# A change to a kernel

A Trainium2 kernel in raw Bass. Each change is traced through the code before it is run; then its result is given, and at the end why.

## The inputs

From the reference program:

~~~python
kernel_name = 'mk_gnn_ffn_d2_gnn_r32_84ba40'
~~~

The reference program's inputs, by name, type and shape:

~~~text
x: float32 [3125, 256]
src: int32 [50000]
dst: int32 [50000]
edge_attr_3: float32 [50000, 3]
edge_weight: float32 [50000]
L0_gnn_weight: float32 [256, 256]
L0_gnn_learnable_diag: float32 [256]
L0_gnn_bias: float32 [256]
L0_ffn_gate_w: float32 [256, 16]
L0_ffn_gate_b: float32 [16]
L0_ffn_w1: float32 [16, 256, 512]
L0_ffn_b1: float32 [16, 512]
L0_ffn_w2: float32 [16, 512, 256]
L0_ffn_b2: float32 [16, 256]
L0_ffn_gamma: float32 [256]
L0_ffn_beta: float32 [256]
L1_gnn_W: float32 [256, 256]
L1_gnn_a_src: float32 [8, 32]
L1_gnn_a_dst: float32 [8, 32]
L1_gnn_edge_W: float32 [256, 3]
L1_gnn_edge_b: float32 [256]
L1_gnn_bias: float32 [256]
L1_ffn_W1: float32 [256, 1024]
L1_ffn_b1: float32 [1024]
L1_ffn_Wg: float32 [1024, 8]
L1_ffn_bg: float32 [8]
L1_ffn_Wd: float32 [8, 1024, 256]
L1_ffn_bd: float32 [8, 256]
~~~

## The kernel

This version passes the check below. Parts that the changes do not touch are left out, as marked.

~~~python
import concourse.bass as bass
from concourse import mybir
from concourse.alu_op_type import AluOpType as ALU
from contextlib import ExitStack, contextmanager
F32 = mybir.dt.float32
I32 = mybir.dt.int32
BF16 = mybir.dt.bfloat16
ACT = mybir.ActivationFunctionType
AX = mybir.AxisListType.X
P = 128
N = 3125
C = 256
KC = C // P
NT = (N + P - 1) // P
NPAD = NT * P
E = 50000
EP, EJ = 125, 400
G = 4
GE = G * P
NG = (E + NT * (GE - 1)) // GE
H, D = 8, 32
# ... lines 22 to 26 left out
EPS = 1e-5
# ... lines 28 to 34 stand in the diff
BIG = 2.0 ** 100
class Chain:
    def __init__(self, eng, sem):
        self.eng, self.sem, self.base, self.n = eng, sem, 0, 0
# ... lines 39 to 42 left out
    def turn(self, i, per):
        self.start, self.per = (self.base + self.n if not hasattr(self, "start") else self.start), per
        self.base, self.n = self.start + i * per, 0
    def end(self, turns):
        assert self.n == self.per, (self.n, self.per)
        self.base, self.n = self.start + turns * self.per, 0
        del self.start
class Pool_:
    def __init__(self, nc, ctx, tag):
        self.nc, self.ctx, self.tag = nc, ctx, tag
    def sb(self, name, shape, dt=F32):
        return self.ctx.enter_context(self.nc.sbuf_tensor(f"{self.tag}_{name}", shape, dt))
    def ps(self, name, shape, dt=F32):
        return self.ctx.enter_context(self.nc.psum_tensor(f"{self.tag}_{name}", shape, dt))
    def sem(self, name):
        sem = self.nc.alloc_semaphore(f"{self.tag}_{name}")
# ... lines 59 to 65 left out
def bc(ap, at, n):
    shape = list(ap.shape)
    ap = ap.unsqueeze(at)
    return ap.broadcast_to(shape[:at] + [n] + shape[at:])
# ... lines 70 to 78 left out
    ip = cst["ip"]
# ... lines 80 to 92 left out
            link(nc.vector.tensor_scalar(cst["ident"][:], cst["iota"][:], ip[:, 0:1], None, ALU.is_equal))
            link(nc.vector.tensor_copy(cst["identb"][:], cst["ident"][:]))
            link(nc.vector.memset(cst["ones"][:], 1.0))
def edge_keys(nc, a, A, cst, ek, rec1, unsorted, dump, x, s_x):
# ... lines 97 to 103 left out
    with nc.Block() as block:
# ... lines 105 to 138 left out
        def _(act):
            S = nc.scalar
            act.wait_ge(s_in, 64)
            S.copy(rec1[:EP, :, 0], src[:EP]).then_inc(s_rec, 1)
            S.copy(rec1[:EP, :, 1], dst[:EP]).then_inc(s_rec, 1)
            S.copy(rec1[:EP, :, 2:5], attr[:EP]).then_inc(s_rec, 1)
            S.copy(rec1[:EP, :, 6], w[:EP]).then_inc(s_rec, 1)
            act.wait_ge(s_rec, 4)
        @block.tensor
# ... lines 148 to 187 stand in the diff
    fill, zero = a.sb("fill", [P, G, 8]), a.sb("zero", [P, G, RW])
    below_ps, total_ps = a.ps("below", [P, 512]), [a.ps(f"total{k}", [P, 512]) for k in range(2)]
    wn, enc, encb, rest = a.sb("wn", [P, KC, 3]), a.sb("enc", [4, C]), a.sb("encb", [4, 3, C], BF16), a.sb("rest", [4, C])
    turned, row_ps = a.ps("turned", [P, 512]), [a.ps(f"row{k}", [P, 512]) for k in range(2)]
    s_chain, s_count, s_sums, s_fill, s_tail, s_rec = (a.sem(m) for m in ("chain", "count", "sums", "fill", "tail", "rec"))
    s_edge, s_over, s_act, s_std, s_wide, s_row, s_seen = (
# ... lines 194 to 196 left out
    with nc.Block() as block:
# ... lines 198 to 234 left out
        def _(dve):
            link, V = Chain(dve, s_chain), nc.vector
            of = [ek[k][:EP] for k in range(2)]
            link(V.tensor_tensor(mask[:EP], bc(of[0], 1, K), bc(cst["iota"][:EP, 0:K], 2, EJ), ALU.is_equal))
# ... lines 239 to 248 left out
            link(V.tensor_copy(w["total"][:], total_ps[0][:, 0:K]))
            link(V.tensor_tensor_scan(first[:], w["total"][:], w["total"][:], 0.0, ALU.add, ALU.max))
            link(V.tensor_tensor(first[:], first[:], w["total"][:], ALU.subtract))
# ... lines 252 to 256 left out
            link(V.tensor_reduce(posf[:EP], seen[:EP].rearrange("p k j -> p j k"), AX, ALU.add))
            V.tensor_copy(rec1[:EP, :, 7], posf[:EP]).then_inc(s_rec, 1)
            dve.wait_ge(s_over, K)
# ... lines 260 to 272 stand in the diff
        def _(pe):
            pe.wait_ge(s_wn, 16)
            for o in range(KC):
                last = nc.tensor.transpose(turned[0:3, o * P:(o + 1) * P], wn[:, o, :], cst["ident"][:])
# ... lines 277 to 279 left out
            nc.tensor.matmul(total_ps[0][:, 0:K], cst["ones"][:EP, :], count[:EP, 0, :], start=True, stop=True).then_inc(s_sums, 1)
            pe.wait_ge(s_count, 2)
# ... lines 282 to 289 stand in the diff
            sp.wait_ge(s_fill, 3)
            sp.dma_start(tab1[E:E + GE].rearrange("(p q) r -> p (q r)", p=P),
# ... lines 292 to 306 left out
def order_edges(nc, a, cst, rec, table, mask, seen, unsorted):
# ... lines 308 to 311 left out
    before, count, total, base = (a.sb(m, [P, NT]) for m in ("before", "count", "total", "base"))
    posf = a.sb("posf", [P, EJ])
    ix = [a.sb(f"ix{s}", [P, B], I32) for s in range(2)]
    rw = [a.sb(f"rw{s}", [P, B, 8]) for s in range(2)]
    below_ps, total_ps = a.ps("below_ps", [P, 512]), a.ps("total_ps", [P, 512])
    s_chain, s_count, s_sums, s_back, s_begin = (a.sem(m) for m in ("chain", "count", "sums", "back", "begin"))
    s_full, s_free = [a.sem(f"full{s}") for s in range(2)], [a.sem(f"free{s}") for s in range(2)]
    with nc.Block() as block:
# ... lines 320 to 331 left out
                    link(V.tensor_tensor(m, bc(digit[:EP], 1, K), bc(cst["iota"][:EP, 0:K], 2, EJ), ALU.is_equal))
# ... lines 333 to 364 left out
                    nc.tensor.matmul(total_ps[:, 0:K], cst["ones"][:EP, :], count[:EP, 0:K], start=True, stop=True).then_inc(s_sums, 1)
# ... lines 366 to 380 left out
        def _(sp):
            with guarded(sp, only_if):
                for d in range(len(digits)):
                    for s in range(2):
                        sp.wait_ge(s_free[s], (d + 1) * turns * 16 * B)
                    if d + 1 < len(digits):
                        sp.dma_start(rec[:EP], table[0:E].rearrange("(p j) r -> p j r", p=EP)).then_inc(s_back, 16)
                        sp.wait_ge(s_back, 16 * (d + 1))
# ... lines 389 to 399 stand in the diff
    spot = a.sb("spot", [P, 2])
# ... lines 401 to 403 left out
    p_m = [a.ps(f"p_m{s}", [P, G, C]) for s in range(2)]
    p_line, p_end = a.ps("p_line", [P, 2 * G * P], BF16), a.ps("p_end", [P, 512])
    p_cnt = p_end[:, P:P + BC]
    (s_chain, s_ix, s_hot, s_turned, s_hott, s_eth, s_mm, s_rw, s_id, s_go, s_fields, s_rcb, s_rct, s_place, s_prep,
     s_line, s_seg, s_back, s_isend, s_cnt, s_penn, s_clear, s_lines) = (a.sem(m) for m in (
         "chain", "ix", "hot", "turned", "hott", "eth", "mm", "rw", "id", "go", "fields", "rcb", "rct", "place", "prep",
         "line", "seg", "back", "isend", "cnt", "penn", "clear", "lines"))
    s_tile, s_free = [a.sem(f"tile{s}") for s in range(8)], [a.sem(f"free{s}") for s in range(RS)]
# ... lines 412 to 418 stand in the diff
    with nc.Block() as block:
# ... lines 420 to 430 stand in the diff
            def store_seg(t):
                w = len(groups(t)) * G * H8
                sp.wait_ge(s_seg, t + 1)
# ... lines 434 to 441 stand in the diff
                    store_seg(g // BG)
                if g % 6 == 5 and g // 6 < E0:
                    e = g // 6
                    sp.dma_start(wts["w1"][:, e], A["L0_ffn_w1"][e].rearrange("(k p) f -> p k f", p=P)).then_inc(s_w1, 16)
# ... lines 446 to 452 stand in the diff
        def _(dve):
            link, V = Chain(dve, s_chain), nc.vector
# ... lines 455 to 464 stand in the diff
                part, spare = low[:, 0:len(gs)], dump[:, 0:len(gs)]
                link(V.tensor_tensor(part, pos, spare, ALU.subtract))
                link(V.tensor_tensor(part, part, real, ALU.mult))
                V.tensor_tensor(ix[:, at, :], part, spare, ALU.add).then_inc(s_ix, 1)
            def attributes(t):
                gs, f = groups(t), fields[t % 2]
# ... lines 471 to 488 left out
                V.tensor_tensor(et[g % ES][:, 0:G * P].rearrange("p (q d) -> p q d", q=G), bc(cst["iota"][:], 1, G),
                                bc(rows[:, g, :, 1], 2, P), ALU.is_equal).then_inc(s_hot, 1)
# ... lines 491 to 513 left out
            link(V.tensor_scalar(spot[:, 0:1], cst["ip"][:], float(ZROW), None, ALU.add))
            link(V.tensor_scalar(spot[:, 1:2], spot[:, 0:1], -1.0, None, ALU.mult))
            records(0)
# ... lines 517 to 525 stand in the diff
                messages(g)
                if g % BG == 2 and t + 1 < NB:
# ... lines 528 to 534 stand in the diff
            T = nc.tensor
            def turn(g):
                t, k, to = g // BG, g % BG, p_hot[g % 2]
# ... lines 538 to 541 left out
                T.transpose(to[:, G * P:(G + 1) * P], rcb[t % 2][:, k * G:(k + 1) * G, :].rearrange("p q f -> p (q f)"),
                            cst["identb"][:]).then_inc(s_rct, 1)
                for q in range(G):
# ... lines 545 to 557 stand in the diff
                pe.wait_ge(s_prep, t + 1)
                if t:
                    pe.wait_ge(s_lines, t)
                T.transpose(p_line[0:w, 0:P], prep[:].rearrange("p c h -> p (c h)")[:, 0:w], cst["identb"][:]).then_inc(s_line, 1)
# ... lines 562 to 567 left out
            def count(t):
                gs = groups(t)
                pe.wait_ge(s_isend, t + 1)
                for g in gs:
                    for q in range(G):
                        c = (g - gs[0]) * G + q
                        last = T.matmul(p_cnt[:, c:c + 1], et[g % ES][:, q * P:(q + 1) * P], isend[:, c * H8:c * H8 + 1],
                                        start=True, stop=True)
# ... lines 576 to 591 stand in the diff
            S = nc.scalar
            def copy_turned(g):
# ... lines 594 to 596 left out
                S.copy(hott[g % 2][:].rearrange("p q d -> p (q d)"), p_hot[g % 2][:, 0:G * P]).then_inc(s_hott, 1)
# ... lines 598 to 613 left out
            def ids(g):
# ... lines 615 to 625 left out
            def copy_ends(t):
# ... lines 627 to 630 left out
                S.copy(isend[:, 0:w], p_end[:, 0:w]).then_inc(s_isend, 1)
# ... lines 632 to 650 stand in the diff
                pool.sem_inc(s_go, 1)
                for q in range(G):
                    nc.gpsimd.indirect_dma_start(
# ... lines 654 to 660 stand in the diff
    hot = [a.sb(f"hot{s}", [P, G, P]) for s in range(2)]
    low = [a.sb(f"low{s}", [P, G]) for s in range(2)]
    part = [a.ps(f"part{s}", [P, 512]) for s in range(2)]
    s_chain, s_hot, s_mm, s_took, s_bias = (a.sem(m) for m in ("chain", "hot", "mm", "took", "bias"))
    s_rows = [a.sem(f"rows{s}") for s in range(RS)]
    with nc.Block() as block:
# ... lines 667 to 680 left out
        def _(dve):
# ... lines 682 to 687 left out
                V.tensor_tensor(hot[g % 2][:], bc(cst["iota"][:], 1, G), bc(low[g % 2][:], 2, P),
                                ALU.is_equal).then_inc(s_hot, 1)
            def take(g):
                b = dve.value_load(gb[0:1, g:g + 1], min_val=0, max_val=NT - 1)
                to = agg[:, bass.ds(b, 1), :].rearrange("p a c -> p (a c)")
# ... lines 693 to 714 left out
HW = H * (D + 1)
HR = C + H
HN = C + H
# ... lines 718 to 749 left out
    def __init__(self, a, tag, per=None):
        self.per = per or TB
# ... lines 752 to 759 left out
        at = self.of(c)
# ... lines 761 to 769 left out
        at = self.of(c)
# ... lines 771 to 773 left out
        at = self.of(c)
# ... lines 775 to 779 left out
    two = range(2)
# ... lines 781 to 787 left out
    s_store = [a.sem(f"store{s}") for s in two]
# ... lines 789 to 912 left out
        top = [a.sb(f"top{r}", [P, NT]) for r in range(ranks)]
# ... lines 914 to 919 left out
                link(V.tensor_scalar(rev[:], cst["iota"][:, 0:K], -1.0, float(K), ALU.mult, ALU.add))
# ... lines 921 to 928 left out
                        link(V.tensor_tensor(eq[:], bc(cst["iota"][:, 0:K], 1, NT), bc(key, 2, K), ALU.is_equal))
# ... lines 930 to 946 left out
def route(nc, a, cst, keys, ranks, K, S, experts, gather_at, scatter_at, first_load=None):
    J = ranks * NT
    mask, room = a.sb("mask", [P, K, J], BF16), a.sb("room", [P, K * max(J, S)])
    seen = room[:, 0:K * J].rearrange("p (k j) -> p k j", j=J)
    cmp = room[0:1, 0:S * K].rearrange("p (s k) -> p s k", k=K)
    before, count, groups, ends, base = (a.sb(m, [P, K]) for m in ("before", "count", "groups", "ends", "base"))
    ti, posf, posi, part = a.sb("ti", [P, K], I32), a.sb("posf", [P, J]), a.sb("posi", [P, J], I32), a.sb("part", [P, J], I32)
# ... lines 954 to 956 left out
    JP = 5
    PARTS = J // JP
    hot, code = ([a.sb(f"{m}{s}", shape, BF16) for s in range(2)] for m, shape in (("hot", [P, JP, P]), ("code", [P, JP, 3, S])))
    at, late = a.sb("at", [P, S]), a.sb("late", [P, S])
    below_ps, total_ps, p_code = a.ps("below", [P, 512]), a.ps("total", [P, 512]), a.ps("p_code", [P, 512])
# ... lines 962 to 976 left out
            link(V.tensor_tensor(mask[:], bc(keys[:], 1, K), bc(cst["iota"][:, 0:K], 2, J), ALU.is_equal))
# ... lines 978 to 1004 left out
                link(V.tensor_tensor(to[:, :, 0, :], bc(cst["iota"][:, 0:S], 1, JP), bc(slot[:, js], 2, S), ALU.is_equal))
                link(V.tensor_tensor(to[:, :, 1, :], to[:, :, 0, :], bc(column[:, js], 2, S), ALU.mult))
                link(V.tensor_scalar(to[:, :, 2, :], to[:, :, 0, :], cst["ip"][:, 0:1], None, ALU.mult))
                V.tensor_tensor(hot[i % 2][:], bc(cst["iota"][:], 1, JP), bc(lane[:, js], 2, P), ALU.is_equal).then_inc(s_hot, 1)
            link(V.tensor_tensor(cmp, bc(cst["iota"][0:1, 0:S], 2, K), bc(ends[0:1], 1, S), ALU.is_ge))
# ... lines 1010 to 1025 left out
            nc.tensor.matmul(total_ps[:, 0:K], cst["ones"][:], count[:], start=True, stop=True).then_inc(s_sums, 1)
# ... lines 1027 to 1032 left out
def run_experts(nc, a, cst, tiles, count, experts, gather_at, scatter_at, rows_table, w1, b1t, FC, w2, b2, func, ytable,
                ready):
    RS = 3
    two, slots = range(2), range(RS)
# ... lines 1037 to 1177 left out
    two = range(2)
# ... lines 1179 to 1420 left out
def hidden1(nc, a, cst, A, x, acc, n, ntab, front):
    w1, w2, b1t, b2b, logits, s_w2 = (front[m] for m in ("w1", "w2", "b1t", "b2b", "logits", "s_w2"))
    two = range(2)
    HS = 4
# ... lines 1425 to 1429 left out
    p_h = [a.ps(f"p_h{s}", [P, 512]) for s in range(HS)]
# ... lines 1431 to 1434 left out
    s_store = a.sem("store")
# ... lines 1436 to 1564 left out
def split(link, V, parts, rest, src):
# ... lines 1566 to 1569 left out
    link(V.tensor_copy(parts[2], rest))
def attention(nc, a, cst, etab, segtab, ewz, ix1, penn, gb, nbucket, hparts, hdram, acc):
# ... lines 1572 to 1579 stand in the diff
    rows = a.sb("rows", [P, RS, G, HR])
    enc = [a.sb(f"enc{s}", [P, G, C]) for s in two]
# ... lines 1582 to 1588 stand in the diff
    msg = [a.sb(f"msg{s}", [P, G, HW]) for s in two]
    p_h = a.ps("p_h", [P, G, C])
    p_z = a.ps("p_z", [P, G, C])
    p_acc = [a.ps(f"p_acc{s}", [P, 512]) for s in two]
    p_adst = a.ps("p_adst", [P, 512])
    p_top = a.ps("p_top", [P, 512])
    p_line, p_back, a_top, a_edge = (p_top[:, k * P:(k + 1) * P] for k in range(4))
    (s_z, s_enc, s_h, s_prod, s_red, s_adst, s_al, s_line, s_chain, s_rb, s_back, s_backc, s_top, s_new, s_fall, s_edge,
     s_dif, s_ex, s_msg, s_wide, s_acc, s_go, s_weight, s_kept, s_total, s_faded) = (a.sem(m) for m in (
         "z", "enc", "h", "prod", "red", "adst", "al", "line", "chain", "rb", "back", "backc", "top", "new", "fall", "edge",
# ... lines 1599 to 1605 stand in the diff
        return hz[g % SE][:, (G + q) * P:(G + q + 1) * P]
# ... lines 1607 to 1613 stand in the diff
                    if t >= 2:
                        sp.wait_ge(s_rb, t - 1)
                    sp.dma_start(seg[t % 2][0:w], segtab[t, 0:w]).then_inc(s_seg[t % 2], 16)
                if g >= SE:
                    sp.wait_ge(s_wide, g - SE + 1)
                    sp.wait_ge(s_edge, (g - SE) // BG + 1)
# ... lines 1620 to 1626 stand in the diff
                for q in range(G):
                    nc.gpsimd.indirect_dma_start(
                        rows[:, g % RS, q, :], None, hdram,
                        bass.IndirectOffsetOnAxis(ap=ix1[:, g, q:q + 1], axis=0)).then_inc(s_rows[g % RS], 16)
        @block.tensor
        def _(pe):
            T = nc.tensor
            def encoders(g):
# ... lines 1635 to 1637 left out
                for i in range(G // 2):
                    last = T.matmul(p_z[:, 2 * i:2 * i + 2, :], hz[g % SE][:, 2 * G * P:ET], ewz[:, 2 * i:2 * i + 2, :],
# ... lines 1640 to 1662 stand in the diff
                w = len(groups(t)) * G * H
                pe.wait_ge(s_al, t + 1)
                T.transpose(p_line[0:w, 0:P], al[t % 2][:].rearrange("p c h -> p (c h)")[:, 0:w],
                            cst["ident"][:]).then_inc(s_line, 1)
            def tops(t):
# ... lines 1668 to 1677 left out
            def edge_tops(t):
                pe.wait_ge(s_new, t + 1)
# ... lines 1680 to 1720 stand in the diff
        def _(act):
# ... lines 1722 to 1727 left out
            def weights(g):
                t, j = g // BG, g % BG
# ... lines 1730 to 1742 stand in the diff
                act.wait_ge(s_back, t + 1)
                S.copy(back[:, 0:w], p_back[:, 0:w]).then_inc(s_backc, 1)
# ... lines 1745 to 1791 stand in the diff
                dve.wait_ge(s_enc, g + 1)
                V.tensor_tensor(e[:], e[:], p_h[:], ALU.mult).then_inc(s_prod, 1)
                dve.wait_ge(s_prod, g + 1)
                V.tensor_reduce(al[t % 2][:, j * G:(j + 1) * G, :].rearrange("p q h -> p (q h)"),
                                e[:].rearrange("p q (h d) -> p (q h) d", h=H), AX, ALU.add).then_inc(s_red, 1)
            def alphas(t):
                gs = groups(t)
                w, at = len(gs) * G, slice(gs[0] % RS, gs[0] % RS + len(gs))
                to = al[t % 2][:, 0:w]
# ... lines 1801 to 1807 left out
            def segments(t):
# ... lines 1809 to 1812 left out
# ... lines 1813 to 1825 stand in the diff
# ... lines 1826 to 1831 left out
            def messages(g):
# ... lines 1833 to 1839 stand in the diff
            def fade(t):
                dve.wait_ge(s_fall, t + 1)
                if t:
# ... lines 1843 to 1854 stand in the diff
                if j == 1 and 0 < t <= NB:
# ... lines 1856 to 1866 stand in the diff
    with ExitStack() as ctx:
        top = Pool_(nc, ctx, "top")
        cst = {n: top.sb(n, [P, P]) for n in ("iota", "lower", "ident", "ones")}
# ... lines 1870 to 1890 stand in the diff
# ... lines 1891 to 1960 left out
~~~

## The check

Each version is built for the chip and then run in the instruction-level simulator with its race detector on. The run must end, and the outputs must be finite and agree with the reference within bounds. A version can fail by a data race, a semaphore race, a deadlock, NaN or inf, wrong values, a read of memory that it has not written, or a refusal by the build. The simulator fills memory that was never written with NaN and refuses most reads of bytes that still belong to an earlier tile. The race detector takes semaphore waits and drains, with what follows from them, as order. Queue order serves between TensorE's matmuls and transposes, except in the row-tile case below; on another engine it does not order a compute instruction's write after an earlier compute instruction's read, whatever the distance. It also counts as data races, when nothing orders them, two engines on one PSUM bank and 32-partition quadrant, reads included; two matmuls from different row tiles of one tiling mode into one bank and quadrant; and two Pool instructions in which different Q7 cores both read or both write the same 16 partitions, the cores being counted from each operand's start partition. A wait on an engine's compute instruction covers its earlier compute instructions. Most reads of SBUF or PSUM bytes last written under another tensor's name are refused, padding included.

## Change 1, to the kernel above

~~~diff
--- before.py
+++ after.py
@@ -28,7 +28,11 @@
 RW = C + 4
 DUMP = E + GE
 BG = 4
-NB = (NG + BG - 1) // BG
+U = 2
+UE = GE // U
+NS = ((E + NT * (UE - 1)) // UE + U - 1) // U
+BU = BG * U
+NB = (NS + BG - 1) // BG
 BC = BG * G
 ET = 2 * G * P + P
 ZROW = NPAD
@@ -148,40 +152,48 @@
         def _(pe):
             pe.wait_ge(s_falls, 1)
             nc.tensor.matmul(falls_ps[0:1, 0:1], cst["ones"][:EP, 0:1], falls[:EP], start=True, stop=True).then_inc(s_sum, 1)
-def window_columns(link, V, cst, total_ps, w, wide):
-    K = NT
-    total, ti, groups, ends, base, cmp, at, start = (
-        w[m] for m in ("total", "ti", "groups", "ends", "base", "cmp", "at", "start"))
-    ip = cst["ip"][:, 0:1]
+def window_columns(link, V, cst, total_ps, w, wide, parts):
+    K, per = NT, GE // parts
+    total, ti, groups, ends, base, cmp, at, start, turn = (
+        w[m] for m in ("total", "ti", "groups", "ends", "base", "cmp", "at", "start", "turn"))
     link(V.tensor_copy(total[:], total_ps[:, 0:K]))
-    link(V.tensor_scalar(ti[:], total[:], float(GE - 1), None, ALU.add))
-    link(V.tensor_scalar(ti[:], ti[:], GE.bit_length() - 1, None, ALU.arith_shift_right))
+    link(V.tensor_scalar(ti[:], total[:], float(per - 1), None, ALU.add))
+    link(V.tensor_scalar(ti[:], ti[:], per.bit_length() - 1, None, ALU.arith_shift_right))
     link(V.tensor_copy(groups[:], ti[:]))
     link(V.tensor_tensor_scan(ends[:], groups[:], groups[:], 0.0, ALU.add, ALU.max))
     link(V.tensor_tensor_scan(base[:], total[:], total[:], 0.0, ALU.add, ALU.max))
     link(V.tensor_tensor(base[:], base[:], total[:], ALU.subtract))
     link(V.tensor_tensor(groups[:], ends[:], groups[:], ALU.subtract))
-    link(V.scalar_tensor_tensor(base[:], groups[:], -float(GE), base[:], ALU.mult, ALU.add))
-    link(V.tensor_scalar(cmp[:], ends[:], ip, None, ALU.is_le))
-    link(V.tensor_reduce(at[:], cmp[:], AX, ALU.add))
-    link(V.tensor_scalar(at[:], at[:], float(K - 1), None, ALU.min))
-    link(V.tensor_scalar(cmp[:], cst["iota"][:, 0:K], at[:, 0:1], None, ALU.is_equal))
-    link(V.tensor_tensor(cmp[:], cmp[:], base[:], ALU.mult))
-    link(V.tensor_reduce(start[:], cmp[:], AX, ALU.add))
-    link(V.scalar_tensor_tensor(start[:], ip, float(GE), start[:], ALU.mult, ALU.add))
-    link(V.tensor_scalar(wide[:, 0, :], cst["ones"][:], at[:, 0:1], None, ALU.mult))
-    return V.tensor_scalar(wide[:, 1, :], cst["ones"][:], start[:, 0:1], None, ALU.mult)
-def window_rows(link, V, row_ps, bucket, starti, gb):
-    link(V.tensor_copy(gb, row_ps[0:1, 0:NG]))
-    link(V.tensor_scalar(starti, row_ps[0:1, P:P + NG], float(E), None, ALU.min))
-    link(V.tensor_scalar(bucket[:], row_ps[:, 0:NG], -float(P), None, ALU.mult))
+    link(V.scalar_tensor_tensor(base[:], groups[:], -float(per), base[:], ALU.mult, ALU.add))
+    for h in range(parts):
+        link(V.tensor_scalar(turn[:], cst["ip"][:], float(parts), float(h), ALU.mult, ALU.add))
+        link(V.tensor_scalar(cmp[:], ends[:], turn[:, 0:1], None, ALU.is_le))
+        link(V.tensor_reduce(at[:], cmp[:], AX, ALU.add))
+        link(V.tensor_scalar(at[:], at[:], float(K - 1), None, ALU.min))
+        link(V.tensor_scalar(cmp[:], cst["iota"][:, 0:K], at[:, 0:1], None, ALU.is_equal))
+        link(V.tensor_tensor(cmp[:], cmp[:], base[:], ALU.mult))
+        link(V.tensor_reduce(start[:], cmp[:], AX, ALU.add))
+        link(V.scalar_tensor_tensor(start[:], turn[:], float(per), start[:], ALU.mult, ALU.add))
+        link(V.tensor_scalar(wide[:, 2 * h, :], cst["ones"][:], at[:, 0:1], None, ALU.mult))
+        last = V.tensor_scalar(wide[:, 2 * h + 1, :], cst["ones"][:], start[:, 0:1], None, ALU.mult)
+        if h + 1 < parts:
+            link(last)
+    return last
+def window_rows(link, V, row_ps, bucket, starti, gb, parts):
+    n = bucket.shape[-1] // parts
+    for h in range(parts):
+        at, to = slice(2 * h * P, 2 * h * P + n), slice(h * n, (h + 1) * n)
+        link(V.tensor_copy(gb[0:1, to], row_ps[0:1, at]))
+        link(V.tensor_scalar(starti[:, to], row_ps[32:33, (2 * h + 1) * P:(2 * h + 1) * P + n], float(E), None, ALU.min))
+        link(V.tensor_scalar(bucket[:, to], row_ps[:, at], -float(P), None, ALU.mult))
 def plan_edges(nc, a, A, cst, ek, rec1, tab1, mtab, mask, seen, buckets, starts, gbs, ewz, x, s_x, mean, scale):
     K = NT
     count, before = a.sb("count", [P, 2, K]), a.sb("before", [P, K])
     posf = a.sb("posf", [P, EJ])
     w = {m: a.sb(m, [P, K], I32 if m == "ti" else F32) for m in ("total", "ti", "groups", "ends", "base")}
-    w["cmp"], w["at"], w["start"] = a.sb("cmp", [P, K]), a.sb("at", [P, 1]), a.sb("start", [P, 1])
-    wide = [a.sb(f"wide{k}", [P, 2, P]) for k in range(2)]
+    w["cmp"], w["at"], w["start"], w["turn"] = a.sb("cmp", [P, K]), a.sb("at", [P, 1]), a.sb("start", [P, 1]), a.sb("turn", [P, 1])
+    parts, slots = (1, U), (NG, NS)
+    wide = [a.sb(f"wide{k}", [P, 2 * parts[k], P]) for k in range(2)]
     edge, over, counted, junk = a.sb("edge", [P, K]), a.sb("over", [P, K + 1]), a.sb("counted", [P, EJ]), a.sb("junk", [P, C])
     square, eps = a.sb("square", [P, NT]), a.sb("eps", [P, 1])
     first = a.sb("first", [P, K])
@@ -260,13 +272,13 @@
             link(V.memset(over[:EP, K:K + 1], -float(EJ)))
             link(V.tensor_tensor(count[:EP, 1, :], over[:EP, 0:K], over[:EP, 1:K + 1], ALU.subtract))
             V.tensor_scalar(count[:EP, 1, :], count[:EP, 1, :], 0.5, None, ALU.mult).then_inc(s_count, 1)
-            window_columns(link, V, cst, total_ps[0], w, wide[0]).then_inc(s_wide, 1)
+            window_columns(link, V, cst, total_ps[0], w, wide[0], parts[0]).then_inc(s_wide, 1)
             dve.wait_ge(s_sums, 2)
             dve.wait_ge(s_wide, 1)
-            window_columns(link, V, cst, total_ps[1], w, wide[1]).then_inc(s_wide, 1)
+            window_columns(link, V, cst, total_ps[1], w, wide[1], parts[1]).then_inc(s_wide, 1)
             for k in range(2):
                 dve.wait_ge(s_row, k + 1)
-                window_rows(link, V, row_ps[k], buckets[k], starts[k][:], gbs[k][:])
+                window_rows(link, V, row_ps[k], buckets[k][:], starts[k], gbs[k][0:1, :], parts[k])
             dve.wait_ge(s_std, 1)
             link(V.reciprocal(scale[:], scale[:]))
         @block.tensor
@@ -282,8 +294,9 @@
             nc.tensor.matmul(total_ps[1][:, 0:K], cst["ones"][:EP, :], count[:EP, 1, :], start=True, stop=True).then_inc(s_sums, 1)
             for k in range(2):
                 pe.wait_ge(s_wide, k + 1)
-                for m in range(2):
-                    last = nc.tensor.transpose(row_ps[k][:, m * P:m * P + NG], wide[k][0:NG, m, :], cst["ident"][0:NG, 0:NG])
+                n = slots[k]
+                for m in range(2 * parts[k]):
+                    last = nc.tensor.transpose(row_ps[k][:, m * P:m * P + n], wide[k][0:n, m, :], cst["ident"][0:n, 0:n])
                 last.then_inc(s_row, 1)
         @block.sync
         def _(sp):
@@ -389,11 +402,11 @@
 def message_rows(nc, a, A, cst, n, tab1, starti, nbucket, gb, dump, mtab, etab, segtab, ix1, penn, wts, s_w1, s_wts):
     H8 = H
     RS, ES = 4, 8
-    sorted1 = a.sb("sorted1", [P, NG, G * 8])
+    sorted1 = a.sb("sorted1", [P, NS, G * 8])
     et = [a.sb(f"et{s}", [P, ET], BF16) for s in range(ES)]
     hott = [a.sb(f"hott{s}", [P, G, P]) for s in range(2)]
     rw = [a.sb(f"rw{s}", [P, G, RW]) for s in range(RS)]
-    ix, low = a.sb("ix", [P, NG, G], I32), a.sb("low", [P, BG, G])
+    ix, low = a.sb("ix", [P, NS, G], I32), a.sb("low", [P, BG, G])
     fields, left = [a.sb(f"fields{s}", [P, BC, PF], BF16) for s in range(2)], a.sb("left", [P, BC, 3])
     rcb = [a.sb(f"rcb{s}", [P, BC, 32], BF16) for s in range(2)]
     prep = a.sb("prep", [P, BC, H8], BF16)
@@ -412,7 +425,7 @@
     s_store, s_segst = [a.sem(f"store{s}") for s in range(ES)], [a.sem(f"segst{s}") for s in range(2)]
     rows = sorted1[:].rearrange("p g (q r) -> p g q r", r=8)
     def groups(t):
-        return range(t * BG, min(t * BG + BG, NG))
+        return range(t * BG, min(t * BG + BG, NS))
     def flat(t):
         at = groups(t)
         return sorted1[:, at[0]:at[-1] + 1, :].rearrange("p g (q r) -> p (g q) r", r=8)
@@ -420,11 +433,12 @@
         @block.sync
         def _(sp):
             def load(g):
-                at = sp.value_load(starti[0:1, g:g + 1], min_val=0, max_val=E)
                 if g >= 8:
-                    sp.wait_ge(s_tile[g % 8], 16 * (g // 8))
-                sp.dma_start(sorted1[:, g, :], tab1[bass.ds(at, GE), :].rearrange("(p q) r -> p (q r)",
-                                                                                 p=P)).then_inc(s_tile[g % 8], 16)
+                    sp.wait_ge(s_tile[g % 8], 16 * U * (g // 8))
+                for h in range(U):
+                    at = sp.value_load(starti[0:1, h * NS + g:h * NS + g + 1], min_val=0, max_val=E)
+                    sp.dma_start(sorted1[:, g, h * G // U * 8:(h + 1) * G // U * 8],
+                                 tab1[bass.ds(at, UE), :].rearrange("(p q) r -> p (q r)", p=P)).then_inc(s_tile[g % 8], 16)
             def store(g):
                 sp.wait_ge(s_eth, g + 1)
                 sp.dma_start(etab[g], et[g % ES][:]).then_inc(s_store[g % ES], 16)
@@ -434,8 +448,8 @@
                 sp.dma_start(segtab[t, 0:w], seg[t % 2][0:w]).then_inc(s_segst[t % 2], 16)
             for g in range(12):
                 load(g)
-            for g in range(NG):
-                if g + 12 < NG:
+            for g in range(NS):
+                if g + 12 < NS:
                     load(g + 12)
                 store(g)
                 if g % BG == 3:
@@ -446,7 +460,7 @@
             small_weights(sp, A, wts, s_wts)
             store_seg(NB - 1)
             for k in range(ES):
-                sp.wait_ge(s_store[k], 16 * ((NG - k + ES - 1) // ES))
+                sp.wait_ge(s_store[k], 16 * ((NS - k + ES - 1) // ES))
             for k in range(2):
                 sp.wait_ge(s_segst[k], 16 * ((NB - k + 1) // 2))
         @block.vector
@@ -455,10 +469,12 @@
             def records(t):
                 gs = groups(t)
                 for g in gs:
-                    dve.wait_ge(s_tile[g % 8], 16 * (g // 8 + 1))
+                    dve.wait_ge(s_tile[g % 8], 16 * U * (g // 8 + 1))
                 at = slice(gs[0], gs[-1] + 1)
                 place, real, pos = rows[:, at, :, 1], rows[:, at, :, 5], rows[:, at, :, 7]
-                V.tensor_tensor(place, place, bc(nbucket[:, at], 2, G), ALU.add).then_inc(s_place, 1)
+                halves = place.rearrange("p g (h q) -> p g h q", h=U)
+                moved = nbucket[:].rearrange("p (h g) -> p g h", h=U)[:, at]
+                V.tensor_tensor(halves, halves, bc(moved, 3, G // U), ALU.add).then_inc(s_place, 1)
                 dve.wait_ge(s_place, t + 1)
                 link(V.scalar_tensor_tensor(real, place, 0.0, real, ALU.is_ge, ALU.mult))
                 link(V.scalar_tensor_tensor(real, place, float(P), real, ALU.is_lt, ALU.mult))
@@ -517,9 +533,9 @@
             attributes(0)
             hots(0)
             hots(1)
-            for g in range(NG):
+            for g in range(NS):
                 t = g // BG
-                if g + 2 < NG:
+                if g + 2 < NS:
                     if (g + 2) % BG == 0:
                         records(t + 1)
                     hots(g + 2)
@@ -528,7 +544,7 @@
                     attributes(t + 1)
                 if g % BG == 1:
                     segments(t)
-                if g % BG == 3 or g == NG - 1:
+                if g % BG == 3 or g == NS - 1:
                     counts(t)
         @block.tensor
         def _(pe):
@@ -545,13 +561,15 @@
                     last = T.transpose(to[:, q * P:(q + 1) * P], et[g % ES][:, q * P:(q + 1) * P], cst["identb"][:])
                 last.then_inc(s_turned, 1)
             def products(g):
-                b = pe.value_load(gb[0:1, g:g + 1], min_val=0, max_val=NT - 1)
-                node = n[:, bass.ds(b, 1), :].rearrange("p a c -> p (a c)")
+                nodes = []
+                for h in range(U):
+                    b = pe.value_load(gb[0:1, h * NS + g:h * NS + g + 1], min_val=0, max_val=NT - 1)
+                    nodes.append(n[:, bass.ds(b, 1), :].rearrange("p a c -> p (a c)"))
                 pe.wait_ge(s_hott, g + 1)
                 if g >= 2:
                     pe.wait_ge(s_rw, g - 1)
                 for q in range(G):
-                    last = T.matmul(p_m[g % 2][:, q, :], hott[g % 2][:, q, :], node, start=True, stop=True)
+                    last = T.matmul(p_m[g % 2][:, q, :], hott[g % 2][:, q, :], nodes[q * U // G], start=True, stop=True)
                 last.then_inc(s_mm, 1)
             def turn_places(t):
                 w = len(groups(t)) * G * H8
@@ -576,16 +594,16 @@
                 last.then_inc(s_cnt, 1)
             turn(0)
             turn(1)
-            for g in range(NG):
+            for g in range(NS):
                 t = g // BG
                 products(g)
-                if g + 2 < NG:
+                if g + 2 < NS:
                     turn(g + 2)
                 if g % BG == 0:
                     turn_places(t)
                 if g % BG == 1:
                     turn_ends(t)
-                if g % BG == 3 or g == NG - 1:
+                if g % BG == 3 or g == NS - 1:
                     count(t)
         @block.scalar
         def _(act):
@@ -632,19 +650,19 @@
             replicate(0)
             copy_turned(0)
             copy_turned(1)
-            for g in range(NG):
+            for g in range(NS):
                 ids(g)
-                if (g + 2) % BG == 0 and g + 2 < NG:
+                if (g + 2) % BG == 0 and g + 2 < NS:
                     replicate((g + 2) // BG)
-                if g + 2 < NG:
+                if g + 2 < NS:
                     copy_turned(g + 2)
                 if g % BG == 0:
                     copy_places(g // BG)
-                if g % BG == 2 or (g == NG - 1 and g % BG < 2):
+                if g % BG == 2 or (g == NS - 1 and g % BG < 2):
                     copy_ends(g // BG)
         @block.gpsimd
         def _(pool):
-            for g in range(NG):
+            for g in range(NS):
                 pool.wait_ge(s_ix, g // BG + 1)
                 pool.wait_ge(s_id, g + 1)
                 pool.wait_ge(s_rw, g + 1)
@@ -654,7 +672,7 @@
                         mtab, bass.IndirectOffsetOnAxis(ap=ix[:, g, q:q + 1], axis=0),
                         rw[g % RS][:, q, :], None).then_inc(s_free[g % RS], 16)
             for s in range(RS):
-                pool.wait_ge(s_free[s], 16 * G * ((NG - s + RS - 1) // RS))
+                pool.wait_ge(s_free[s], 16 * G * ((NS - s + RS - 1) // RS))
 def message_sums(nc, a, cst, mtab, starti, nbucket, gb, agg, x, wts, s_wts):
     RS = 6
     rows = [a.sb(f"rows{s}", [P, G, RW]) for s in range(RS)]
@@ -1572,8 +1590,8 @@
     RS, SE = 12, 10
     two = range(2)
     LAG = 7
-    apart = a.sb("apart", [P, NB, BG, BG + 1], BF16)
-    tops, spread = a.sb("tops", [P, BG + 1, H], BF16), a.sb("spread", [P, BG, H, BG + 1])
+    ids, other = a.sb("ids", [P, U * NS + 1]), a.sb("other", [P, BU, BU + 1], BF16)
+    tops, spread = a.sb("tops", [P, BU + 1, H], BF16), a.sb("spread", [P, BU, H, BU + 1], BF16)
     hz = [a.sb(f"hz{s}", [P, ET], BF16) for s in range(SE)]
     seg = [a.sb(f"seg{s}", [P, 2, P], BF16) for s in two]
     hot = [a.sb(f"hot{s}", [P, G, P]) for s in two]
@@ -1582,7 +1600,7 @@
     al = [a.sb(f"al{s}", [P, BC, H]) for s in two]
     run, back = a.sb("run", [P, P]), a.sb("back", [P, P], BF16)
     cand = a.sb("cand", [P, BC, H])
-    ntop = [a.sb(f"ntop{s}", [P, BG, H], BF16) for s in two]
+    ntop = [a.sb(f"ntop{s}", [P, BU, H], BF16) for s in two]
     fall = [a.sb(f"fall{s}", [P, H]) for s in two]
     total, faded = a.sb("total", [P, HW]), a.sb("faded", [P, HW])
     ex = [a.sb(f"ex{s}", [P, BC, H]) for s in two]
@@ -1599,7 +1617,7 @@
          "dif", "ex", "msg", "wide", "acc", "go", "weight", "kept", "total", "faded"))
     s_rows, s_hz, s_seg = ([a.sem(f"{m}{s}") for s in range(k)] for m, k in (("rows", RS), ("hz", SE), ("seg", 2)))
     def groups(t):
-        return range(t * BG, min(t * BG + BG, NG))
+        return range(t * BG, min(t * BG + BG, NS))
     def hot_of(g, q):
         return hz[g % SE][:, q * P:(q + 1) * P]
     def hott_of(g, q):
@@ -1607,7 +1625,7 @@
     with nc.Block() as block:
         @block.sync
         def _(sp):
-            for g in range(NG):
+            for g in range(NS):
                 t = g // BG
                 if g % BG == 0:
                     w = len(groups(t)) * G * H
@@ -1620,7 +1638,7 @@
                 sp.dma_start(hz[g % SE][:], etab[g]).then_inc(s_hz[g % SE], 16)
         @block.gpsimd
         def _(pool):
-            for g in range(NG):
+            for g in range(NS):
                 if g >= RS:
                     pool.wait_ge(s_msg, g - RS + 1)
                     pool.sem_inc(s_go, 1)
@@ -1640,23 +1658,25 @@
                                     start=True, stop=True)
                 last.then_inc(s_z, 1)
             def destinations(g):
-                b = pe.value_load(gb[0:1, g:g + 1], min_val=0, max_val=NT - 1)
-                node = hparts[:, bass.ds(b, 1), :, :].rearrange("p a k c -> p (a k) c")
+                nodes = []
+                for h in range(U):
+                    b = pe.value_load(gb[0:1, h * NS + g:h * NS + g + 1], min_val=0, max_val=NT - 1)
+                    nodes.append(hparts[:, bass.ds(b, 1), :, :].rearrange("p a k c -> p (a k) c"))
+                    held[U * g + h] = b
                 if g:
                     pe.wait_ge(s_prod, g)
                 for q in range(G):
                     for k in range(3):
-                        last = T.matmul(p_h[:, q, :], hott_of(g, q), node[:, k, H:HN], start=(k == 0), stop=(k == 2))
+                        last = T.matmul(p_h[:, q, :], hott_of(g, q), nodes[q * U // G][:, k, H:HN], start=(k == 0), stop=(k == 2))
                 last.then_inc(s_h, 1)
-                held[g] = b
-                return node
-            def offsets(g, node):
+                return nodes
+            def offsets(g, nodes):
                 if g >= BG:
                     pe.wait_ge(s_al, g // BG)
                 for q in range(G):
                     c = g % BG * G + q
                     for k in range(3):
-                        last = T.matmul(p_adst[:, c * H:(c + 1) * H], hott_of(g, q), node[:, k, 0:H],
+                        last = T.matmul(p_adst[:, c * H:(c + 1) * H], hott_of(g, q), nodes[q * U // G][:, k, 0:H],
                                         start=(k == 0), stop=(k == 2))
                 last.then_inc(s_adst, 1)
             def line(t):
@@ -1680,41 +1700,46 @@
                 for g in groups(t):
                     for q in range(G):
                         c = g % BG * G + q
-                        last = T.matmul(a_edge[:, c * H:(c + 1) * H], hott_of(g, q), ntop[t % 2][:, g % BG, :],
+                        last = T.matmul(a_edge[:, c * H:(c + 1) * H], hott_of(g, q), ntop[t % 2][:, g % BG * U + q * U // G, :],
                                         start=True, stop=True)
                 last.then_inc(s_edge, 1)
-            def sums(g, b):
-                t, j = g // BG, g % BG
+            def sums(g):
                 pe.wait_ge(s_msg, g + 1)
                 pe.wait_ge(s_wide, g + 1)
                 pe.wait_ge(s_weight, g + 1)
-                if g >= 2:
-                    pe.wait_ge(s_kept, g - 1)
+                if g:
+                    pe.wait_ge(s_kept, U * g)
                 for q in range(G):
-                    T.matmul(p_acc[g % 2][:, 0:HW], hot[g % 2][:, q, :], msg[g % 2][:, q, :], start=(q == 0), stop=False)
-                if j == 0:
-                    pe.wait_ge(s_faded, t + 1)
-                    past = faded[:]
+                    T.matmul(p_acc[q * U // G][:, 0:HW], hot[g % 2][:, q, :], msg[g % 2][:, q, :],
+                             start=(q * U % G == 0), stop=False)
+                past(U * g)
+            def past(u):
+                if u % BU == 0:
+                    pe.wait_ge(s_faded, u // BU + 1)
+                    old = faded[:]
                 else:
-                    pe.wait_ge(s_kept, g)
-                    past = acc[:, bass.ds(b, 1), :].rearrange("p a c -> p (a c)")
-                T.matmul(p_acc[g % 2][:, 0:HW], cst["ident"][:], past, start=False, stop=True).then_inc(s_acc, 1)
+                    pe.wait_ge(s_kept, u)
+                    old = acc[:, bass.ds(held.pop(u), 1), :].rearrange("p a c -> p (a c)")
+                T.matmul(p_acc[u % U][:, 0:HW], cst["ident"][:], old, start=False, stop=True).then_inc(s_acc, 1)
             held = {}
             encoders(0)
-            node = destinations(0)
-            for s in range(NG + LAG + 3):
+            nodes = destinations(0)
+            for s in range(NS + LAG + 3):
                 t, j = s // BG, s % BG
                 if j == 0 and 0 < t <= NB:
                     line(t - 1)
-                if s < NG:
-                    offsets(s, node)
-                if s + 1 < NG:
+                if s < NS:
+                    offsets(s, nodes)
+                if s + 1 < NS:
                     encoders(s + 1)
-                    node = destinations(s + 1)
+                if 0 <= s - LAG - 1 < NS:
+                    past(U * (s - LAG - 1) + 1)
+                if s + 1 < NS:
+                    nodes = destinations(s + 1)
                 if j == 0 and 0 < t <= NB:
                     tops(t - 1)
-                if 0 <= s - LAG < NG:
-                    sums(s - LAG, held.pop(s - LAG))
+                if 0 <= s - LAG < NS:
+                    sums(s - LAG)
                 if j == 1 and 0 < t <= NB:
                     edge_tops(t - 1)
         @block.scalar
@@ -1730,13 +1755,13 @@
                 if j == 0:
                     act.wait_ge(s_ex, t + 1)
                 if g >= 2:
-                    act.wait_ge(s_acc, g - 1)
+                    act.wait_ge(s_acc, U * (g - 2) + 1)
                 S.copy(msg[g % 2][:].rearrange("p q (h d) -> p q h d", d=D + 1)[:, :, :, D:D + 1],
                        ex[t % 2][:, j * G:(j + 1) * G, :].unsqueeze(3)).then_inc(s_weight, 1)
             def widen(g):
                 act.wait_ge(s_hz[g % SE], 16 * (g // SE + 1))
                 if g >= 2:
-                    act.wait_ge(s_acc, g - 1)
+                    act.wait_ge(s_acc, U * (g - 2) + 1)
                 S.copy(hot[g % 2][:], hz[g % SE][:, 0:G * P].rearrange("p (q d) -> p q d", q=G)).then_inc(s_wide, 1)
             def copy_back(t):
                 w = len(groups(t)) * G * H
@@ -1745,47 +1770,45 @@
             def falls(t):
                 act.wait_ge(s_new, t + 1)
                 S.activation(fall[t % 2][:], fall[t % 2][:], ACT.Exp).then_inc(s_fall, 1)
-            def keep_total(g):
-                b = act.value_load(gb[0:1, g:g + 1], min_val=0, max_val=NT - 1)
-                act.wait_ge(s_acc, g + 1)
-                S.copy(acc[:, bass.ds(b, 1), :].rearrange("p a c -> p (a c)"), p_acc[g % 2][:, 0:HW]).then_inc(s_kept, 1)
-                if g % BG == BG - 1:
-                    S.copy(total[:], p_acc[g % 2][:, 0:HW]).then_inc(s_total, 1)
+            def keep_total(u):
+                g, h = u // U, u % U
+                b = act.value_load(gb[0:1, h * NS + g:h * NS + g + 1], min_val=0, max_val=NT - 1)
+                act.wait_ge(s_acc, u + 1)
+                S.copy(acc[:, bass.ds(b, 1), :].rearrange("p a c -> p (a c)"), p_acc[h][:, 0:HW]).then_inc(s_kept, 1)
+                if u % BU == BU - 1:
+                    S.copy(total[:], p_acc[h][:, 0:HW]).then_inc(s_total, 1)
             def exponents(t):
                 w = len(groups(t)) * G
                 act.wait_ge(s_dif, t + 1)
                 S.activation(ex[t % 2][:, 0:w], al[t % 2][:, 0:w], ACT.Exp).then_inc(s_ex, 1)
             encodings(0)
             widen(0)
-            for s in range(NG + LAG + 3):
+            for s in range(NS + LAG + 3):
                 t, j = s // BG, s % BG
-                if 0 <= s - LAG < NG:
+                if 0 <= s - LAG < NS:
                     weights(s - LAG)
-                if 0 <= s - LAG - 1 < NG:
-                    keep_total(s - LAG - 1)
-                if s + 1 < NG:
+                if 0 <= s - LAG - 1 < NS:
+                    keep_total(U * (s - LAG - 1))
+                if s + 1 < NS:
                     encodings(s + 1)
+                if 0 <= s - LAG - 1 < NS:
+                    keep_total(U * (s - LAG - 1) + 1)
                 if j == 0 and 0 < t <= NB:
                     copy_back(t - 1)
                 if j == 1 and 0 < t <= NB:
                     falls(t - 1)
                 if j == 2 and 0 < t <= NB:
                     exponents(t - 1)
-                if 0 < s - LAG + 1 < NG:
+                if 0 < s - LAG + 1 < NS:
                     widen(s - LAG + 1)
-            act.wait_ge(s_kept, NG)
+            act.wait_ge(s_kept, U * NS)
         @block.vector
         def _(dve):
             link, V = Chain(dve, s_chain), nc.vector
-            def same_windows():
-                ids = msg[1][:].rearrange("p q c -> p (q c)")
-                known = ids[:, 1:NB * BG + 1].rearrange("p (t j) -> p t j", j=BG)
-                past = ids[:, 0:NB * BG].rearrange("p (t j) -> p t j", j=BG)
-                link(V.memset(ids[:, 0:NB * BG + 1], 1.0))
-                link(V.tensor_copy(ids[:, 1:NG + 1], nbucket[:]))
-                link(V.tensor_tensor(apart[:, :, :, 0], known, past[:, :, 0:1].broadcast_to([P, NB, BG]), ALU.is_equal))
-                link(V.tensor_tensor(apart[:, :, :, 1:BG + 1], bc(known, 2, BG), bc(known, 3, BG), ALU.is_equal))
-                link(V.tensor_scalar(apart[:], apart[:], -1.0, BIG, ALU.add, ALU.mult))
+            def windows():
+                link(V.memset(ids[:, 0:1], 1.0))
+                link(V.tensor_copy(ids[:, 1:U * NS + 1].rearrange("p (g h) -> p g h", h=U),
+                                   nbucket[:].rearrange("p (h g) -> p g h", h=U)))
             def products(g):
                 t, j, e = g // BG, g % BG, enc[g % 2]
                 dve.wait_ge(s_h, g + 1)
@@ -1813,13 +1836,17 @@
                 V.tensor_tensor(run[0:w], run[0:w], seg[t % 2][0:w, 1, :], ALU.mult).then_inc(s_rb, 1)
             def maxima(t):
                 gs = groups(t)
-                n, w = len(gs), len(gs) * G
+                n, w = U * len(gs), len(gs) * G
+                own = ids[:, U * gs[0] + 1:U * gs[0] + 1 + n]
+                link(V.tensor_tensor(other[:, 0:n, 0:n + 1], bc(own, 2, n + 1), bc(ids[:, U * gs[0]:U * gs[0] + n + 1], 1, n),
+                                     ALU.not_equal))
+                link(V.tensor_scalar(other[:, 0:n, 0:n + 1], other[:, 0:n, 0:n + 1], -BIG, None, ALU.mult))
                 dve.wait_ge(s_top, t + 1)
                 link(V.tensor_tensor(cand[:, 0:w], a_top[:, 0:w * H].rearrange("p (c h) -> p c h", h=H),
                                      bc(penn[:, t * BC:t * BC + w], 2, H), ALU.add))
-                link(V.tensor_reduce(tops[:, 1:n + 1, :], cand[:, 0:w].rearrange("p (g q) h -> p g h q", q=G), AX, ALU.max))
-                link(V.tensor_tensor(spread[:, 0:n, :, 0:n + 1], bc(tops[:, 0:n + 1, :].rearrange("p i h -> p h i"), 1, n),
-                                     bc(apart[:, t, 0:n, 0:n + 1], 2, H), ALU.add))
+                link(V.tensor_reduce(tops[:, 1:n + 1, :], cand[:, 0:w].rearrange("p (g q) h -> p g h q", q=G // U), AX, ALU.max))
+                link(V.tensor_tensor(spread[:, 0:n, :, 0:n + 1], bc(other[:, 0:n, 0:n + 1], 2, H),
+                                     bc(tops[:, 0:n + 1, :].rearrange("p i h -> p h i"), 1, n), ALU.add))
                 link(V.tensor_reduce(ntop[t % 2][:, 0:n, :], spread[:, 0:n, :, 0:n + 1], AX, ALU.max))
                 link(V.tensor_tensor(fall[t % 2][:], spread[:, 0, :, 0], ntop[t % 2][:, 0, :], ALU.subtract))
                 V.tensor_copy(tops[:, 0, :], ntop[t % 2][:, n - 1, :]).then_inc(s_new, 1)
@@ -1833,7 +1860,7 @@
                 t, j = g // BG, g % BG
                 dve.wait_ge(s_ex, t + 1)
                 if g >= 2:
-                    dve.wait_ge(s_acc, g - 1)
+                    dve.wait_ge(s_acc, U * (g - 2) + 1)
                 V.tensor_tensor(msg[g % 2][:].rearrange("p q (h d) -> p q h d", d=D + 1)[:, :, :, 0:D],
                                 rows[:, g % RS, :, 0:C].rearrange("p q (h d) -> p q h d", d=D),
                                 bc(ex[t % 2][:, j * G:(j + 1) * G, :], 3, D), ALU.mult).then_inc(s_msg, 1)
@@ -1843,12 +1870,12 @@
                     dve.wait_ge(s_total, t)
                 V.tensor_tensor(faded[:].rearrange("p (h d) -> p h d", d=D + 1), total[:].rearrange("p (h d) -> p h d", d=D + 1),
                                 bc(fall[t % 2][:], 2, D + 1), ALU.mult).then_inc(s_faded, 1)
-            same_windows()
+            windows()
             link(V.memset(tops[:, 0, :], -BIG))
             link(V.memset(total[:], 0.0))
-            for s in range(NG + LAG + 3):
+            for s in range(NS + LAG + 3):
                 t, j = s // BG, s % BG
-                if s < NG:
+                if s < NS:
                     products(s)
                 if j == 0 and 0 < t <= NB:
                     segments(t - 1)
@@ -1856,11 +1883,11 @@
                     maxima(t - 1)
                 if j == 2 and 0 < t <= NB:
                     differences(t - 1)
-                if 0 <= s - LAG < NG:
+                if 0 <= s - LAG < NS:
                     messages(s - LAG)
-                if 0 <= s - LAG < NG and (s - LAG) % BG == 0:
+                if 0 <= s - LAG < NS and (s - LAG) % BG == 0:
                     fade((s - LAG) // BG)
-                if s < NG and (j == BG - 1 or s == NG - 1):
+                if s < NS and (j == BG - 1 or s == NS - 1):
                     alphas(t)
 def build(nc, A, out):
     spent.clear()
@@ -1870,21 +1897,21 @@
         cst["identb"], cst["ip"] = top.sb("identb", [P, P], BF16), top.sb("ip", [P, 1])
         with ExitStack() as c1:
             constants(nc, Pool_(nc, c1, "const"), cst)
-        gb = [top.sb(f"gb{k}", [1, NG], I32) for k in range(2)]
-        ix1, penn = top.sb("ix1", [P, NG, G], I32), top.sb("penn", [P, NG * G])
+        gb = [top.sb(f"gb{k}", [33, n], I32) for k, n in enumerate((NG, U * NS))]
+        ix1, penn = top.sb("ix1", [P, NS, G], I32), top.sb("penn", [P, NS * G])
         ewz = top.sb("ewz", [P, G, C], BF16)
         s_x = top.sem("x_in")
         tab1 = nc.dram_tensor("tab1", (E + GE, 8), F32, kind="Internal").ap()
         mtab = nc.dram_tensor("mtab", (DUMP + 4 * GE, RW), F32, kind="Internal").ap()
         ntab = nc.dram_tensor("ntab", (NPAD, C), F32, kind="Internal").ap()
         hdram = nc.dram_tensor("hdram", (NPAD + P, HR), F32, kind="Internal").ap()
-        etab = nc.dram_tensor("etab", (NG, P, ET), BF16, kind="Internal").ap()
+        etab = nc.dram_tensor("etab", (NS, P, ET), BF16, kind="Internal").ap()
         segtab = nc.dram_tensor("segtab", (NB, P, 2, P), BF16, kind="Internal").ap()
         x = top.sb("x", [P, NT, C])
         with ExitStack() as cx:
             b = Pool_(nc, cx, "plan")
-            starts = [b.sb(f"start{k}", [1, NG], I32) for k in range(2)]
-            buckets = [b.sb(f"bucket{k}", [P, NG]) for k in range(2)]
+            starts = [places[32:33, :] for places in gb]
+            buckets = [b.sb(f"bucket{k}", [P, n]) for k, n in enumerate((NG, U * NS))]
             dump = b.sb("dump", [P, 4, G])
             mean, scale = b.sb("mean", [P, NT]), b.sb("scale", [P, NT])
             with ExitStack() as c2:
~~~

### Trace

Step 1. Hunks in order.
- Constants: U=2, UE=256, NS, BU=8; NB now follows NS.
- `window_columns`/`window_rows`: a loop over `parts`; `turn` [P,1], `wide` [P,2*parts,P]; starts are read from PSUM row 32.
- `plan_edges`: new shapes and calls; the PE transposes `2*parts[k]` blocks into `row_ps[k]`.
- `message_rows`: NS replaces NG; two loads per group on `s_tile`; two nodes per group in `products`; `place` is moved per half.
- `attention` buffers: `ids`, `other`, larger `tops`/`ntop`, bf16 `spread`; `apart` goes.
- `attention` PE: `destinations`/`offsets`/`edge_tops` per half; `sums` fills both `p_acc` banks; `past(u)`; `held`.
- `attention` ACT: waits on `s_acc` scaled by U; `keep_total(u)` twice per step.
- `attention` DVE: `windows`, `maxima`, the `messages` wait.
- `build`: `gb` [33,n], `starts = places[32:33, :]`, buckets [P,n], `etab` by NS.

Step 2. Numbers. NT=25. NG=(50000+25*511)//512=122. Half windows: (50000+25*255)//256=220, so NS=110 and NB=28. The last batch t=27 holds groups 108 and 109. 110%4=2, as 122%4=2 was, so the tail conditions (`g == NS - 1 and g % BG < 2`) still fire at g=109.

Step 3. Are window columns indexed alike everywhere? `turn = ip*2 + h`, so partition g yields window 2g+h. It is transposed to block m=2h (bucket) and 2h+1 (start), four blocks of 128 fp32, exactly one 2 KiB bank. `window_rows` takes `2*h*P : 2*h*P+110` and writes columns h*110 to h*110+109. Readers use `h * NS + g`. They agree. Every row of `row_ps` holds the same value because `wide` is ones times a per-partition scalar, so row 32 serves as well as row 0, and partition 32 in PSUM goes to partition 32 of `gb`. Before the h=1 pass `link(last)` runs, and the final write increments `s_wide`. Nothing is open here.

Step 4. Loads. With G//U=2, half h fills columns 16h..16h+15, and `UE`=256 gives p=128, q=2. Each group raises `s_tile[g%8]` by 32; `records` waits 32*(g//8+1), and load(8) waits 32 before reissuing on semaphore 0. Only complete totals are waited on, which is what the Trainium skill's DMA page requires where two transfers share a semaphore. Start is at most E and E+256 lies inside E+GE.
The `w1` loads fire at g%6==5 while g//6 < E0, and g%6==5 alone holds up to g=107, which is e=17; E0 is in left-out lines, so whether it exceeds 18 is not decided here.

Step 5. `records`: `halves` is [P,4,2,2] with steps 32, 16, 8; `moved` is [P,4,2] broadcast to [P,4,2,2]. The shapes match. `products` picks `nodes[q*U//G]`: q=0,1 → 0, q=2,3 → 1. This is right.

Step 6. `maxima`, first batch: n=8, `own`=ids[1:9], compared with ids[0:9]; ids[0]=1.0 matches no bucket (all are ≤0). `other` is 0 or 1, then 0 or -2^100. `tops[:,1:9]` takes the max over q pairs, c//2=2g+h, the index `edge_tops` uses. Max in bf16 loses nothing, because `tops` is already bf16. Last batch: n=4, w=8. `ids` is fully written by `windows` before use, under its own name. The values hold.

Step 7. `held`: entries with u%8==0 are not popped. Whether Python lifetime governs registers is not shown; no verdict rests on it.

Step 8. Does the split chain deadlock? Let m=s-7.
- ACT step s: weights(m), keep_total(2m-2), encodings, keep_total(2m-1).
- PE step s: offsets, encoders, past(2m-1), destinations, sums(m) ending in past(2m).

past(2m-1) waits `s_kept` ≥ 2m-1, given by keep_total(2m-2). That needs only past(2m-2), from PE step s-1. encodings needs encoders, which precede past(2m-1). keep_total(2m-1) waits `s_acc` ≥ 2m, given by past(2m-1). sums(m) waits `s_kept` ≥ 2m. At m=4, past(8) waits `s_faded` ≥ 2; fade(1) waits `s_total` ≥ 1, given by keep_total(7). No cycle appears.

Step 9. Reuse of `msg` and `hot`: the wait `s_acc` ≥ 2(g-2)+1 is met by past(2(g-2)), which follows all four matmuls of sums(g-2) on the PE, and MATMULs complete in order. The wait covers them.

Step 10. Reuse of `p_acc`. `keep_total` has two readers of the bank: `S.copy(acc[...], p_acc[h][:, 0:HW]).then_inc(s_kept, 1)`, then for u%8==7 `S.copy(total[:], p_acc[h][:, 0:HW]).then_inc(s_total, 1)`. For u=7, h=1, so the second copy reads p_acc[1] after `s_kept` has reached 8. Does the next writer of p_acc[1] wait for it? That writer is sums(4), at q=2: `T.matmul(p_acc[q * U // G]..., start=(q * U % G == 0)`, with start True. Before it the PE waits:
- `s_msg` ≥ 5: messages(4) waits `s_ex` and `s_acc` ≥ 5, and precedes fade(1) on the DVE, so it does not follow `s_total`.
- `s_wide` ≥ 5: widen(4) ran in ACT step s=10.
- `s_weight` ≥ 5: weights(4) comes before keep_total(6) and keep_total(7) in ACT step 11.
- `s_kept` ≥ 8: given by the first copy of keep_total(7), not the second.

At s=11, j=3, so no `line`, `tops` or `edge_tops` brings another wait. destinations(12) waits `s_prod` ≥ 12, whose sources are encodings(11) and older.
The `s_faded` wait, which does follow `s_total`, stands in `past(U * g)`, after the four matmuls. So the PE write at q=2 and the ACT read into `total` are unordered.

Step 11. Was the old form covered? There sums(4) wrote p_acc[0] while the total copy of group 3 read p_acc[1]; the next write to p_acc[1] was sums(5), behind the `s_faded` wait in sums(4). Indexing the banks by half removed that distance. The same now happens at each batch start, m=4, 8, ..., 108.

Step 12. Consequence. The Trainium skill's PSUM page says that a TensorE write and a ScalarE read of one bank and quadrant at once collide, and that semaphores must guard by bank; here even the columns 0:HW are identical. If the matmul came first, `total` would hold new partial sums, a wrong value, but the missing order itself is reported on any schedule.

Step 13. Weighing. Windows, loads, maxima and wait counts close. The unordered pair of `S.copy(total...)` against sums(4) at q=2 is certain. A register or space refusal is only possible. The forecast is a data race on p_acc[1] in the attention stage.

Verdict before the run: it fails with a data race (chance of passing: 4 in 100).

### Result

The version failed with a data race.

~~~text
PsumBankConflict: PSUM bank conflict (core 0): PE WRITE(att_p_acc1) and the earlier Activation READ(att_p_acc1) both use PSUM bank 5, partitions 0-31, and nothing orders them: the earlier instruction is Activation instruction #1094 and engine PE is only synchronized with Activation instructions through #1093.
Prior Instruction I-46922 : ACT TensorCopy out=[dt.float32@att_total_set:[[264, 128], [1, 264]]] in=[dt.float32@att_p_acc1_set:[[512, 128], [1, 264]]]  update:S[att_total]++1
Current Instruction I-31679 :  PE Matmult out=[dt.float32@att_p_acc1_set:[[512, 128], [1, 264]]] in=[dt.float32@att_msg0_set+528:[[1056, 128], [1, 264]], dt.float32@att_hot0_set+256:[[512, 128], [1, 128]]] start_tensor_calc=True stop_tensor_calc=False tile_size=(128, 128) tile_position=(0, 0) 
~~~

## Trying a fix

Step 10 found this fault: Activation #1094 is the `total` copy, #1093 presumably the `acc` copy raising `s_kept`, and the PE Matmult into `att_p_acc1` (bank 5) is the q=2 matmul of `sums`. Copying `total` first lets the existing `s_kept` wait cover both reads.

~~~diff
--- before.py
+++ after.py
@@ -1775,7 +1775,7 @@
                 b = act.value_load(gb[0:1, h * NS + g:h * NS + g + 1], min_val=0, max_val=NT - 1)
                 act.wait_ge(s_acc, u + 1)
-                S.copy(acc[:, bass.ds(b, 1), :].rearrange("p a c -> p (a c)"), p_acc[h][:, 0:HW]).then_inc(s_kept, 1)
                 if u % BU == BU - 1:
                     S.copy(total[:], p_acc[h][:, 0:HW]).then_inc(s_total, 1)
+                S.copy(acc[:, bass.ds(b, 1), :].rearrange("p a c -> p (a c)"), p_acc[h][:, 0:HW]).then_inc(s_kept, 1)
             def exponents(t):
                 w = len(groups(t)) * G
~~~

`sums(4)` already waits for `s_kept` ≥ 8; that increment now follows both reads of `p_acc[1]`, and a wait on a compute instruction covers earlier compute instructions of its engine. Counts and space stay the same. `fade` needs only `total`, whose overwrite still follows the `s_acc` wait, so no cycle arises. The remaining risk is a fault after batch 0, or wrong values, that the race hid. A pass is likely. Chance of passing: 86 in 100.

The patched version passed the check.

The pass confirms that the new order of the two copies closes the race and that nothing behind it fails the check; the patched version was not run on a chip. This cures the fault: both reads now precede the awaited count. At a batch start the matmuls of `sums` into `p_acc[0]` now also wait for the `total` copy. Of the two copies `fade` needs only the one into `total`; it also waits for `s_fall`, which the new order leaves as it was.

## Why change 1 failed

By the Trainium skill's PSUM page, a TensorE write and a ScalarE read of one bank and quadrant need a semaphore between them, or risk `PSUM_COLLISION` and spoiled data; ScalarE's queue is strict FIFO, so the later copy's count covers the earlier one. Alternating banks by `g % 2` had put the `s_faded` wait ahead of the bank's next write. Whether timing brings the overlap on a chip was not run.

The trace in hindsight. The forecast of the trace was right, by the real cause. Step 10 decided it, and Step 11 gives the former protection correctly. Steps 4 and 7 left open the `w1` load count and the life of the held registers; both rested on unseen code, and the pass of the patched version shows that neither fails the check.

To carry over. When a change lets a buffer, such as a PSUM bank, be reused sooner, list every reader of the old contents and check that the next writer waits, directly or through another engine, for the last compute instruction that reads it on each engine or for something ordered after it. A count raised by an earlier reader is not enough.
